# Cosine-similarity attention, then expert mixtures and a state-space scan

A Trainium2 kernel in raw Bass, and a series of changes to it. Each change is traced through the code, then its result is given.

`attention` runs eight passes of 32 slots, two heads to a pass, followed by a tail; `heads` calls each engine's `slot` function in the same slot order. In a slot the tensor engine writes scores into SC and weighted values into OP, and prepares the next head by projecting into M0 and transposing through M1, two banks that it shares with the output products and output transposes. ScalarE takes the exponentials and copies projections and transposes out of PSUM, VectorE does the normalization side and adds the output products to `t["x"]`, and GpSimd does powers, low parts and divisions. Semaphores that count calls order every producer, reader and buffer reuse, with counts computed from the slot tables. `mixtures` then sorts tokens by expert with indirect DMAs, runs the expert products tile by tile, gathers the results and runs a state scan between the two layers.

## The inputs

The reference program's inputs, by name, type and shape:

~~~text
L0_attn_x: float32 [2, 1024, 128]
L0_attn_w_q: float32 [128, 1024]
L0_attn_w_kv: float32 [128, 2048]
L0_attn_w_out: float32 [1024, 128]
L0_attn_b_out: float32 [128]
L0_attn_scale: float32 [1, 16, 1, 1]
L0_ffn_gate_w: float32 [8, 128]
L0_ffn_wg: float32 [8, 512, 128]
L0_ffn_wu: float32 [8, 512, 128]
L0_ffn_wd: float32 [8, 128, 512]
L1_attn_a_log: float32 [128, 16]
L1_attn_b: float32 [128, 16]
L1_attn_c: float32 [128, 16]
L1_attn_dt_w: float32 [128, 128]
L1_attn_dt_b: float32 [128]
L1_attn_conv_w: float32 [128, 1, 3]
L1_attn_conv_b: float32 [128]
L1_ffn_router_w: float32 [8, 128]
L1_ffn_w_fc: float32 [8, 512, 128]
L1_ffn_w_proj: float32 [8, 128, 512]
L1_ffn_shared_fc: float32 [512, 128]
L1_ffn_shared_proj: float32 [128, 512]
~~~

## The kernel

This version passes the check below. Parts that the changes do not touch are left out, as marked.

~~~python
import concourse.bass as bass
from concourse import mybir
from contextlib import ExitStack
F32 = mybir.dt.float32
F16 = mybir.dt.float16
BF16 = mybir.dt.bfloat16
U32 = mybir.dt.uint32
ALU = mybir.AluOpType
ACT = mybir.ActivationFunctionType
AX = mybir.AxisListType.X
P = 128
B, S, D = 2, 1024, 128
T = B * S
NT = T // P
H, DH = 16, 64
QKV = 3 * DH
E = 8
FF = 512
NC = FF // P
DS = 16
EPS = 1e-5
def high(ap):
    return ap.bitcast(BF16)
def wait(eng, sem, count):
    if not isinstance(count, int) or count > 0:
        eng.wait_ge(sem, count)
SLOTS = 16
QW = 256
KT = 4
PB = 5
LAG = 3
PJ = 8
VW = 130
STK = 5 * DH
WCH = 4
TAIL = 32
RESIDUAL_AT = 14
GROUP_AT = (0, 3, 5, 7)
SUM_AT = (1, 4, 6, 8)
VALUE_AT = (1, 4, 9, 15)
VALUE_LOW_AT = (1, 4, 10, 15)
NORM_AT = (4, 6, 8, 10)
TURN_AT = (6, 8, 9, 10, 11, 12, 13, 14)
OUT_TURN_AT = (24, 28, 31, 32, 35, 36, 37, 41)
OUT_AT = (41, 44, 46, 50, 58, 60, 62, 63)
UP_HIGH_AT = (18, 26)
UP_LOW_AT = (20, 28)
def proj_slot(j):
    return GROUP_AT[j // 2] + j % 2
def tp_slot(j):
    return TURN_AT[j]
def at_slot(place, s, n=PJ):
    return next((j for j in range(n) if place(j) == s), None)
def before(place, s, n=PJ):
    return sum(place(j) < s for j in range(n))
def turn_slot(u):
    return OUT_TURN_AT[u]
def out_slot(u):
    return OUT_AT[u]
def out_unit(s, place):
    for back in (0, 1):
        if (u := at_slot(place, s + 2 * SLOTS * back)) is not None:
            return back, u
    return None
def out_before(s, place):
    return before(place, s) + before(place, s + 2 * SLOTS) - PJ
class Semaphores:
    def __init__(self, nc, tag):
        self.nc, self.tag, self.made = nc, tag, []
    def __call__(self, name):
        self.made.append(self.nc.alloc_semaphore(name=f"{name}_{self.tag}"))
        return self.made[-1]
    def end(self):
        self.nc.clear_and_free_semaphores(self.made)
        self.nc.all_engine_barrier()
# ... lines 76 to 98 left out
    def clear(self, eng):
        eng.memset(self.t["zero"][:, :], 0.0).then_inc(self.s_zero, 1)
# ... lines 101 to 126 left out
    def scalar(self, eng):
        eng.wait_ge(self.s_sum, 4)
        eng.activation(self.en[:, :], self.ab[:, :], ACT.Exp).then_inc(self.s_exp, 1)
        eng.wait_ge(self.s_exp, 1)
        eng.activation(self.ln[:, :], self.en[:, :], ACT.Ln, bias=1.0).then_inc(self.s_exp, 1)
def attention(nc, io, t):
    es = ExitStack()
    sem = Semaphores(nc, "at")
    def sb(name, shape, dt):
        return es.enter_context(nc.sbuf_tensor(name, shape, dt))
    def ps(name, shape, dt):
        return es.enter_context(nc.psum_tensor(name, shape, dt))
    with es:
        w_hi = sb("w_hi", [P, H * QKV], F16)
        w_lo = sb("w_lo", [P, H * QKV], F16)
        xT_hi = sb("xT_hi", [P, T], F16)
        xT_lo = sb("xT_lo", [P, T], F16)
        wo = sb("wo", [P, H // 2 * D], F32)
        esc = sb("esc", [P, H], F32)
        scl = sb("scl", [P, H], F32)
        cur_esc = sb("cur_esc", [P, 2], F32)
        cur_nesc = sb("cur_nesc", [P, 2], F32)
        raw = sb("raw", [P, 4, 4, QKV], F32)
        sq = sb("sq", [P, 2, 4, 2, DH], F32)
        ss = sb("ss", [P, 2, 4, 2], F32)
        rn = sb("rn", [P, 2, 4, 2], F32)
        nrm = sb("nrm", [P, 2, 4, 2, DH], F32)
        stk = sb("stk", [P, 4, 4, STK], F16)
        QK = sb("QK", [P, 2, 3, T], F16)
        V = sb("V", [P, 2, NT, VW], F16)
        Pr = sb("Pr", [P, PB, KT, QW], F32)
        Pl = sb("Pl", [P, PB, KT, QW], F16)
        rden = sb("rden", [P, 4, 2], F32)
        osum = sb("osum", [P, 2, 2, DH], F32)
        Ob = sb("Ob", [P, NT, 2 * DH], F32)
        OT = sb("OT", [P, PJ, 2, P], F32)
        half = t["half"]
        bout = sb("bout", [P, D], F32)
        w_f32 = QK[:, 1, :, :].rearrange("p k t -> p (k t)").bitcast(F32)
        xT_f32 = Pr[:, 0:2, :, :].rearrange("p a b c -> p (a b c)")
        ss2 = sb("ss2", [P, 2, 4, 2], F32)
        wst = sb("wst", [P, 2 * FF], F32)
        SC = [ps(f"SC{i}", [P, KT, QW], F32) for i in range(2)]
        OP = [ps(f"OP{i}", [P, 512], F32) for i in range(2)]
        M0 = ps("M0", [P, 512], F32)
        M1 = ps("M1", [P, 512], F32)
        s_loaded = {k: sem("s_ld_" + k) for k in ("x", "wo", "scl")}
        s_w_loaded = [sem(f"s_w_loaded{c}") for c in range(WCH)]
        s_x_loaded = [sem(f"s_x_loaded{m}") for m in range(2)]
        s_ones = sem("s_ones")
        s_w_high = sem("s_w_high")
        s_w_low = sem("s_w_low")
        s_x_high = sem("s_x_high")
        s_x_low = sem("s_x_low")
        s_scales = sem("s_scales")
        s_head_scale = sem("s_head_scale")
        s_scores = sem("s_scores")
        s_exps = sem("s_exps")
        s_low_probs = sem("s_low_probs")
        s_av_products = sem("s_av_products")
        s_av_read = sem("s_av_read")
        s_inverse_sums = sem("s_inverse_sums")
        s_projected = sem("s_projected")
        s_raw_read = sem("s_raw_read")
        s_squares = sem("s_squares")
        s_square_sums = sem("s_square_sums")
        s_clamped = sem("s_clamped")
        s_inverse_norms = sem("s_inverse_norms")
        s_normalized = sem("s_normalized")
        s_v_high = sem("s_v_high")
        s_v_low = sem("s_v_low")
        s_qk_high = sem("s_qk_high")
        s_k_copied = sem("s_k_copied")
        s_qk_low = sem("s_qk_low")
        s_turned = sem("s_turned")
        s_outputs = sem("s_outputs")
        s_out_turned = sem("s_out_turned")
        s_out_turned_read = sem("s_out_turned_read")
        s_out_product = sem("s_out_product")
        s_out_added = sem("s_out_added")
        s_residual = sem("s_residual")
        s_half = sem("s_half")
        s_up_loaded = sem("s_up_loaded")
        s_up_high = sem("s_up_high")
        s_up_low = sem("s_up_low")
        s_ident = sem("s_ident")
        s_turned_read_vector = sem("s_turned_read_vector")
        s_turned_read_scalar = sem("s_turned_read_scalar")
        constants = Constants(nc, t, io, sb, sem)
        block = es.enter_context(nc.Block())
        def heads(eng, emit, constants=None):
            for s in range(2 * SLOTS):
                emit(0, s)
            for i in range(1, H // 2):
                for s in range(2 * SLOTS):
                    emit(i, s)
            for s in range(TAIL):
                emit(H // 2, s)
                if s == SLOTS // 2 and constants:
                    constants(eng)
        def projection_bank(h, j):
            return OP[0] if isinstance(h, int) and h == 0 and j % 2 else M0
        def chunk(c):
            return slice(c * H * QKV // WCH, (c + 1) * H * QKV // WCH)
        def out_bank(i, u):
            return SC[0][:, 0, :] if isinstance(i, int) and i == H // 2 - 1 and u % 2 else M0[:, 0:2 * P]
        def ended(i):
            return isinstance(i, int) and i == H // 2
        def prepares(i, s):
            return not (isinstance(i, int) and 2 * i + s // SLOTS >= H - 1)
        def started(i, back):
            return not (isinstance(i, int) and i - back < 0)
        def exists(i, back):
            return started(i, back) and not (ended(i) and not back)
        @block.sync
        def _(eng):
            for c in range(WCH):
                eng.dma_start(w_f32[:, chunk(c)], io["wqkv"][:, chunk(c)]).then_inc(s_w_loaded[c], 16)
                if c == 0:
                    for m in range(2):
                        cs = slice(S * m, S * m + S)
                        eng.dma_start(xT_f32[:, cs], io["xT"][:, cs]).then_inc(s_x_loaded[m], 16)
                    eng.dma_start(scl[:, :], io["scale"].partition_broadcast(P)).then_inc(s_loaded["scl"], 16)
            eng.dma_start(wo[:, :], io["wout"]).then_inc(s_loaded["wo"], 16)
            eng.dma_start(t["x"][:, :, :], io["x"].rearrange("(t p) d -> p t d", p=P)).then_inc(s_loaded["x"], 16)
            eng.dma_start(bout[:, :], io["b_out"].partition_broadcast(P)).then_inc(s_loaded["x"], 16)
            constants.sync(eng)
            def load(i):
                wait(eng, s_up_low, 2 * i)
                eng.dma_start(wst[:, :], io["up0"][:, bass.ds(2 * FF * i, 2 * FF)]).then_inc(s_up_loaded, 16)
            for i in range(H // 2):
                load(i)
        @block.tensor
        def _(eng):
            ident16, ident32 = t["ident16"], t["ident32"]
            def m0_free(h, j, i, s, here=0):
                wait(eng, s_squares, 8 * h + j)
                wait(eng, s_out_added, 8 * i + out_before(s + here, out_slot))
            def m1_free(h, j, i, s, here=0):
                wait(eng, s_turned_read_vector, 4 if h else (j + 1) // 2)
                wait(eng, s_turned_read_scalar, 8 * h - 4 + j if h else j // 2)
                wait(eng, s_out_turned_read, 8 * i + out_before(s + here, turn_slot))
            def proj(h, j):
                for r in range(2):
                    tile = 2 * j + r
                    out = projection_bank(h, j)[:, QKV * r:QKV * r + QKV]
                    hi, lo = xT_hi[:, P * tile:P * tile + P], xT_lo[:, P * tile:P * tile + P]
                    wh, wl = w_hi[:, bass.ds(QKV * h, QKV)], w_lo[:, bass.ds(QKV * h, QKV)]
                    eng.matmul(out, hi, wh, start=True, stop=False)
                    eng.matmul(out, hi, wl, start=False, stop=False)
                    mm = eng.matmul(out, lo, wh, start=False, stop=True)
                mm.then_inc(s_projected, 1)
            def transposes(h, j):
                g = j // 2
                wait(eng, s_qk_high, 4 * h + g + 1)
                wait(eng, s_k_copied, 4 * h + g + 1)
                wait(eng, s_qk_low, 4 * h + g + 1)
                m1 = M1[:, :].bitcast(F16)
                for kind in range(3):
                    at = (0, 2 * DH, 3 * DH)[kind]
                    for r in range(2):
                        mm = eng.transpose(m1[:, (2 * kind + r) * P:(2 * kind + r + 1) * P],
                                           stk[:, g, 2 * (j % 2) + r, at:at + P], ident16[:, :])
                mm.then_inc(s_turned, 1)
            def scores(i, s):
                n, h, b = 32 * i + s, 2 * i + s // SLOTS, s // SLOTS
                s %= SLOTS
                bat, q, kh = s // 8, s % 8 // 2, s % 2
                if s == 0:
                    wait(eng, s_turned_read_vector, 4)
                    wait(eng, s_turned_read_scalar, 8 * h + 4)
                wait(eng, s_exps, n - 1)
                for kt in range(KT):
                    key = bat * S + (kh * KT + kt) * P
                    rhs = QK[:, b, 0, bat * S + q * QW:bat * S + q * QW + QW]
                    out = SC[s % 2][:, kt, :]
                    eng.matmul(out, QK[:, b, 1, key:key + P], rhs, start=True, stop=False)
                    mm = eng.matmul(out, QK[:, b, 2, key:key + P], rhs, start=False, stop=True)
                mm.then_inc(s_scores, 1)
            def av(i, s):
# ... lines 307 to 316 left out
                for kt in range(KT):
                    tile = bat * 8 + kh * KT + kt
                    for r in range(2):
                        hi = high(Pr[:, n % PB, kt, P * r:P * r + P])[:, 1::2]
                        lo = Pl[:, n % PB, kt, P * r:P * r + P]
                        at = VW * r
                        first = kh == 0 and kt == 0 and r == 0
                        last = kh == 1 and kt == KT - 1 and r == 1
                        eng.matmul(OP[u % 2][:, at:at + 129], hi, V[:, b, tile, 0:129],
                                   start=first, stop=False, skip_group_check=True)
                        mm = eng.matmul(OP[u % 2][:, at:at + 65], lo, V[:, b, tile, 0:65],
                                        start=False, stop=last, skip_group_check=True)
                mm.then_inc(s_av_products, 1)
            def out_transposes(i, u):
                wait(eng, s_outputs, 16 * i + 8 + u + 1)
                for r in range(2):
                    mm = eng.transpose(M1[:, P * r:P * r + P], Ob[:, 2 * u + r, :], ident32[:, :])
                mm.then_inc(s_out_turned, 1)
            def out_product(i, u):
                wait(eng, s_out_turned_read, 8 * i + u + 1)
                for r in range(2):
                    mm = eng.matmul(out_bank(i, u)[:, P * r:P * r + P], OT[:, u, r, :],
                                    wo[:, bass.ds(D * i, D)], start=True, stop=True)
                mm.then_inc(s_out_product, 1)
            def slot(i, s):
                h, sh = 2 * i + s // SLOTS, s % SLOTS
                pj, tp = before(proj_slot, sh), before(tp_slot, sh)
                if not prepares(i, s):
                    pj, tp = (0, 0) if ended(i) or s >= SLOTS else (pj, tp)
                nh = H if not prepares(i, s) else h + 1
                if isinstance(i, int) and i == 0 and s == SLOTS:
                    eng.wait_ge(s_w_low, WCH)
                if not ended(i):
                    scores(i, s)
                if s >= LAG and not ended(i):
                    av(i, s - LAG)
                elif s < LAG and started(i, 1):
                    av(i - 1, s + 2 * SLOTS - LAG)
                if (x := out_unit(s, turn_slot)) and exists(i, x[0]):
                    m1_free(nh, tp, i, s)
                    out_transposes(i - x[0], x[1])
                if (x := out_unit(s, out_slot)) and exists(i, x[0]):
                    if ended(i):
                        wait(eng, s_exps, 2 * SLOTS * (H // 2))
                        wait(eng, s_out_added, 8 * i + out_before(s, out_slot) - 1)
                    else:
                        m0_free(nh, pj, i, s)
                    out_product(i - x[0], x[1])
                if prepares(i, s):
                    if (j := at_slot(proj_slot, sh)) is not None:
                        m0_free(h + 1, j, i, s, 1)
                        proj(h + 1, j)
                    if (j := at_slot(tp_slot, sh)) is not None:
                        m1_free(h + 1, j, i, s, 1)
                        transposes(h + 1, j)
            eng.wait_ge(s_w_low, 1)
            eng.wait_ge(s_ident, 4)
            for j in range(PJ):
                eng.wait_ge(s_x_low, j // (PJ // 2) + 1)
                wait(eng, s_squares, j - 1)
                proj(0, j)
            for j in range(PJ):
                m1_free(0, j, 0, 0)
                transposes(0, j)
            eng.wait_ge(s_loaded["wo"], 16)
            eng.wait_ge(s_squares, PJ)
            heads(eng, slot)
        @block.scalar
        def _(eng):
            def read_proj(h, hb, j):
                J, G, g, b = 8 * h + j, 4 * h + j // 2, j // 2, j // 2 % 2
                r = 2 * (j % 2)
                wait(eng, s_projected, J + 1)
                if j % 2 == 0:
                    wait(eng, s_normalized, G - 3)
                    wait(eng, s_v_low, G - 3)
                    wait(eng, s_square_sums, G - 1)
                m0 = projection_bank(h, j)[:, 0:2 * QKV].rearrange("p (r c) -> p r c", r=2)
                eng.activation(raw[:, g, r:r + 2, :], m0, ACT.Copy).then_inc(s_raw_read, 1)
                eng.activation(sq[:, b, r:r + 2, :, :], m0[:, :, 0:2 * DH].rearrange("p r (k d) -> p r k d", k=2),
                               ACT.Square).then_inc(s_squares, 1)
            def high_values(h, hb, g):
                wait(eng, s_raw_read, 8 * h + 2 * g + 2)
                wait(eng, s_av_products, SLOTS * (h - 1))
                eng.activation(V[:, hb, 4 * g:4 * g + 4, 0:DH], raw[:, g, :, 2 * DH:QKV], ACT.Copy).then_inc(
                    s_v_high, 1)
            def read_transposes(h, hb, j):
                wait(eng, s_turned, 8 * h + j + 1)
                eng.activation(QK[:, hb, :, 2 * P * j:2 * P * j + 2 * P],
                               M1[:, :].bitcast(F16)[:, 0:6 * P].rearrange("p (k c) -> p k c", k=3),
                               ACT.Copy).then_inc(s_turned_read_scalar, 1)
            def read_out_transposes(i, u):
                wait(eng, s_out_turned, 8 * i + u + 1)
                eng.activation(OT[:, u, :, :], M1[:, 0:2 * P].rearrange("p (r c) -> p r c", r=2), ACT.Copy).then_inc(
                    s_out_turned_read, 1)
            def exps(i, s):
                n, b = 32 * i + s, s // SLOTS
                if s % SLOTS == 0:
                    wait(eng, s_head_scale, 4 * i + 2 * b + 2)
                wait(eng, s_scores, n + 1)
                wait(eng, s_av_products, n - PB + 1)
                eng.activation(Pr[:, n % PB, :, :], SC[s % 2][:, :, :], ACT.Exp,
                               bias=cur_nesc[:, b:b + 1],
                               scale=cur_esc[:, b:b + 1]).then_inc(s_exps, 1)
            def slot(i, s):
                h, sh = 2 * i + s // SLOTS, s % SLOTS
                if isinstance(i, int) and i == 0 and s == TURN_AT[0]:
                    eng.wait_ge(s_w_low, WCH)
                if not ended(i):
                    exps(i, s)
                if (x := out_unit(s, turn_slot)) and exists(i, x[0]):
                    read_out_transposes(i - x[0], x[1])
                if prepares(i, s):
                    prepare(h + 1, (s // SLOTS + 1) % 2, sh)
                if s in UP_HIGH_AT and not ended(i):
                    high_up(i, UP_HIGH_AT.index(s))
            def high_up(i, c):
                wait(eng, s_up_loaded, 16 * i + 16)
                eng.activation(t["w0h"][:, bass.ds(2 * FF * i + FF * c, FF)], wst[:, FF * c:FF * c + FF],
                               ACT.Copy).then_inc(s_up_high, 1)
            def prepare(h, hb, s):
                if (j := at_slot(proj_slot, s)) is not None:
                    read_proj(h, hb, j)
                if (g := at_slot(VALUE_AT.__getitem__, s, 4)) is not None:
                    high_values(h, hb, g)
                if (j := at_slot(tp_slot, s)) is not None:
                    read_transposes(h, hb, j)
            for m in range(2):
# ... lines 445 to 461 left out
        def _(eng):
# ... lines 463 to 484 left out
            def copy_keys(h, hb, g):
                G, b = 4 * h + g, g % 2
                wait(eng, s_turned, 8 * (h - 1) + 2 * g + 2)
                eng.tensor_copy(stk[:, g, :, 4 * DH:5 * DH], nrm[:, b, :, 1, :]).then_inc(s_k_copied, 1)
            def read_transposes(h, hb, j):
                wait(eng, s_turned, 8 * h + j + 1)
                eng.tensor_copy(QK[:, hb, :, 2 * P * j:2 * P * j + 2 * P].bitcast(U32),
                                M1[:, 0:3 * P].bitcast(U32).rearrange("p (k c) -> p k c", k=3)).then_inc(
                                    s_turned_read_vector, 1)
# ... lines 494 to 500 left out
            def low_weights(c):
                eng.wait_ge(s_w_high, c + 1)
                eng.tensor_tensor(w_lo[:, chunk(c)], w_f32[:, chunk(c)], w_hi[:, chunk(c)],
                                  ALU.subtract).then_inc(s_w_low, 1)
            def start_residual():
                eng.wait_ge(s_loaded["x"], 32)
                eng.tensor_tensor(t["x"][:, :, :], t["x"][:, :, :],
                                  bout[:, :].unsqueeze(1).to_broadcast([P, NT, D]), ALU.add).then_inc(s_residual, 1)
# ... lines 509 to 516 left out
            def add_out(i, u):
                wait(eng, s_out_product, 8 * i + u + 1)
                acc = t["x"][:, 2 * u:2 * u + 2, :]
                eng.tensor_tensor(acc, acc, out_bank(i, u).rearrange("p (r c) -> p r c", r=2),
                                  ALU.add).then_inc(s_out_added, 1)
            def head_scale(b, h):
                wait(eng, s_exps, SLOTS * (h - 1))
                eng.tensor_copy(cur_esc[:, b:b + 1], esc[:, bass.ds(h, 1)]).then_inc(s_head_scale, 1)
                eng.tensor_scalar(cur_nesc[:, b:b + 1], esc[:, bass.ds(h, 1)], -1.0, None, ALU.mult).then_inc(
                    s_head_scale, 1)
            def prepare(h, hb, s):
                if s == 0:
                    head_scale(hb, h)
                if (g := at_slot(NORM_AT.__getitem__, s, 4)) is not None:
                    normalize(h, hb, g)
                    high_parts(h, hb, g)
                    copy_keys(h, hb, g)
                if (g := at_slot(SUM_AT.__getitem__, s, 4)) is not None:
                    square_sums(h, hb, g)
            def slot(i, s):
                h, sh = 2 * i + s // SLOTS, s % SLOTS
                if not ended(i):
                    low_probs(i, s)
                if isinstance(i, int) and i == 0:
                    if s == RESIDUAL_AT:
                        start_residual()
                if (x := out_unit(s, out_slot)) and exists(i, x[0]):
                    if isinstance(i, int) and i < 2:
                        eng.wait_ge(s_residual, 1)
                    add_out(i - x[0], x[1])
                if prepares(i, s):
                    prepare(h + 1, (s // SLOTS + 1) % 2, sh)
                if s % 2 == 0:
                    if s >= 4 and not ended(i):
                        read_out(i, s - 4)
                    elif s < 4 and started(i, 1):
                        read_out(i - 1, s + 2 * SLOTS - 4)
                if s in UP_LOW_AT and not ended(i):
                    low_up(i, UP_LOW_AT.index(s))
            def low_up(i, c):
                wait(eng, s_up_high, 2 * i + c + 1)
                at = bass.ds(2 * FF * i + FF * c, FF)
                eng.tensor_tensor(t["w0l"][:, at], wst[:, FF * c:FF * c + FF], t["w0h"][:, at],
                                  ALU.subtract).then_inc(s_up_low, 1)
# ... lines 561 to 565 left out
                cs = slice(S * m, S * m + S)
                eng.wait_ge(s_x_high, m + 1)
                eng.tensor_tensor(xT_lo[:, cs], xT_f32[:, cs], xT_hi[:, cs], ALU.subtract).then_inc(s_x_low, 1)
            eng.wait_ge(s_scales, 1)
            head_scale(0, 0)
            square_sums(0, 0, 0)
            for g in range(4):
                if g < 3:
                    square_sums(0, 0, g + 1)
                normalize(0, 0, g)
                high_parts(0, 0, g)
                copy_keys(0, 0, g)
                if g:
                    low_weights(g)
                    read_transposes(0, 0, 2 * (g - 1))
            read_transposes(0, 0, 6)
            heads(eng, slot, constants.vector)
        @block.gpsimd
        def _(eng):
            def divide(i, s):
                b, u = s // SLOTS, s % SLOTS // 2
                m = 16 * i + 8 * b + u
                wait(eng, s_av_read, m + 1)
                wait(eng, s_inverse_sums, m + 1)
                eng.tensor_tensor(Ob[:, 2 * u:2 * u + 2, DH * b:DH * b + DH], osum[:, u % 2, :, :],
                                  rden[:, u % 4, :].unsqueeze(2).to_broadcast([P, 2, DH]), ALU.mult).then_inc(
                                      s_outputs, 1)
            def inverse_norms(h, hb, g):
                G, b = 4 * h + g, g % 2
                wait(eng, s_clamped, G + 1)
                wait(eng, s_normalized, G - 1)
                eng.tensor_tensor(rn[:, b, :, :], ss2[:, b, :, :],
                                  half[:, 0:1].unsqueeze(2).to_broadcast([P, 4, 2]), ALU.pow).then_inc(s_inverse_norms, 1)
            def low_values(h, hb, g):
                G, b = 4 * h + g, g % 2
                wait(eng, s_raw_read, 8 * h + 2 * g + 2)
                wait(eng, s_v_high, G + 1)
                v = V[:, hb, 4 * g:4 * g + 4, :]
                eng.tensor_tensor(v[:, :, DH + 1:2 * DH + 1], raw[:, g, :, 2 * DH:QKV], v[:, :, 0:DH],
                                  ALU.subtract).then_inc(s_v_low, 1)
            def low_parts(h, hb, g):
                G, b = 4 * h + g, g % 2
                wait(eng, s_qk_high, G + 1)
                both = stk[:, g, :, 0:4 * DH].rearrange("p t (k x) -> p t k x", k=2)
                eng.tensor_tensor(both[:, :, :, DH:2 * DH], nrm[:, b, :, :, :], both[:, :, :, 0:DH],
                                  ALU.subtract).then_inc(s_qk_low, 1)
            def prepare(h, hb, s):
                if (g := at_slot(VALUE_LOW_AT.__getitem__, s, 4)) is not None:
                    low_values(h, hb, g)
                if (g := at_slot(NORM_AT.__getitem__, s, 4)) is not None:
                    low_parts(h, hb, g)
                if (g := at_slot(SUM_AT.__getitem__, s, 4)) is not None:
                    inverse_norms(h, hb, g)
            def slot(i, s):
                h, sh = 2 * i + s // SLOTS, s % SLOTS
                if prepares(i, s):
                    prepare(h + 1, (s // SLOTS + 1) % 2, sh)
                if s % 2 == 0:
                    if s >= 4 and not ended(i):
                        divide(i, s - 4)
                    elif s < 4 and started(i, 1):
                        divide(i - 1, s + 2 * SLOTS - 4)
            for m in (t["ident16"], t["ident32"]):
                eng.memset(m[:, :], 0.0).then_inc(s_ident, 1)
            eng.memset(half[:, :], -0.5).then_inc(s_half, 1)
            eng.wait_ge(s_ident, 2)
            for m in (t["ident16"], t["ident32"]):
                eng.affine_select(out=m[:, :], in_=m[:, :], compare_op=ALU.not_equal, fill=1.0, base=0,
                                  pattern=[[-1, P]], channel_multiplier=1).then_inc(s_ident, 1)
            constants.clear(eng)
            eng.wait_ge(s_half, 1)
            inverse_norms(0, 0, 0)
            for g in range(4):
                if g < 3:
                    inverse_norms(0, 0, g + 1)
                low_values(0, 0, g)
                low_parts(0, 0, g)
            heads(eng, slot, constants.gpsimd)
    sem.end()
TB = NT // B
TILES = 23
SORTED = TILES * P
LAG2 = 2
CHUNK = 6
CHUNKS = 4
HR = 3
YR = 8
NEA = 4
DT_MIN = 0.001
DT_RANGE = 0.1 - 0.001
SHARED_0 = 2 * TILES
SPARSE_2 = SHARED_0 + TB
SHARED_1 = SPARSE_2 + TILES
SPARSE_3 = SHARED_1 + TB
UNITS = SPARSE_3 + TILES
def sorted_tile(u):
    for phase, first in enumerate((0, TILES, SPARSE_2, SPARSE_3)):
        if first <= u < first + TILES:
            return phase, u - first
    return None
def sorted_before(u):
    return sum(sorted_tile(v) is not None for v in range(u))
def shared_tile(u):
    for b, first in enumerate((SHARED_0, SHARED_1)):
        if first <= u < first + TB:
            return b, u - first
    return None
def shared_before(u):
    return sum(shared_tile(v) is not None for v in range(u))
def chunk_tiles(c):
    return slice(CHUNK * c, min(CHUNK * c + CHUNK, TILES))
def mixtures(nc, io, t, out):
    es = ExitStack()
    sem = Semaphores(nc, "mx")
    with es:
        def sb(name, shape, dt):
            return es.enter_context(nc.sbuf_tensor(name, shape, dt))
# ... lines 683 to 721 left out
        AB = [es.enter_context(nc.psum_tensor(f"AB{i}", [P, 512], F32)) for i in range(2)]
        UB = [es.enter_context(nc.psum_tensor(f"UB{i}", [P, 512], F32)) for i in range(2)]
        YB = [es.enter_context(nc.psum_tensor(f"YB{i}", [P, 512], F32)) for i in range(2)]
        DB = es.enter_context(nc.psum_tensor("DB", [P, 512], F32))
        XB = es.enter_context(nc.psum_tensor("XB", [P, 512], F32))
# ... lines 727 to 750 left out
        def turn_bank(l, b, h):
            return (AB if (l, b) == (1, 1) else UB if l == 2 else YB)[h]
        def route_bank(ph):
            return (DB, XB, UB[0], UB[0])[ph]
        @block.sync
        def _(eng):
            def load(ph, c):
                J = TILES * ph
                js = chunk_tiles(c)
                eng.wait_ge(s_scattered[ph], 16 * 2 * TB)
                wait(eng, s_sorted_turned, J - TILES + js.stop)
                rows = xs[ph % 2].rearrange("(j p) c -> p j c", p=P)
                eng.dma_start(xg[:, js, :], rows[:, js, :]).then_inc(s_sorted_loaded[c], 16)
            def store(ph, j):
                J = TILES * ph + j
                eng.wait_ge(s_down_read, J + 1)
                eng.dma_start(ys[ph % 2][P * j:P * j + P, :], yb[:, J % YR, :]).then_inc(s_y_stored[J % YR], 16)
            def store_out(b):
                n = 6 + b
                rows = out[b].rearrange("(t p) d -> p t d", p=P)
                for h in range(2):
                    eng.wait_ge(s_rows, TB * n + 4 * h + 4)
                    at = TB * b + 4 * h
                    eng.dma_start(rows[:, 4 * h:4 * h + 4, :], x[:, at:at + 4, :]).then_inc(s_out, 16)
            eng.dma_start(stage, io["up1"]).then_inc(s_w1_loaded, 16)
            eng.dma_start(wd1[:, :], io["wd1"]).then_inc(s_wd1_loaded, 16)
            for c in range(CHUNKS):
                load(0, c)
            for j in range(TILES):
                store(0, j)
                if j in (14, 17, 20):
                    load(1, (j - 14) // 3)
            load(1, 3)
            for j in range(TILES):
                store(1, j)
            for c in range(CHUNKS):
                load(2, c)
            for j in range(TILES):
                store(2, j)
            for c in range(CHUNKS):
                load(3, c)
            for j in range(TILES):
                store(3, j)
            for b in range(B):
                store_out(b)
            eng.wait_ge(s_out, 16 * 2 * B)
        @block.tensor
        def _(eng):
# ... lines 799 to 832 left out
            def sorted_turn(u):
                ph, j = sorted_tile(u)
                J = TILES * ph + j
# ... lines 836 to 856 left out
            def up_products(u):
                if sorted_tile(u):
# ... lines 859 to 861 left out
                    xh, xlo = xgT[:, u % HR, 0, :], xgT[:, u % HR, 1, :]
                else:
                    b, k = shared_tile(u)
                    l, first = 1, E * FF
# ... lines 866 to 889 left out
            def down_products(u):
                if sorted_tile(u):
                    l, first = sorted_tile(u)[0] // 2, weight_at[u]
                else:
                    l, first = 1, E * FF
                if l == 0:
                    eng.wait_ge(s_hidden, u + 1)
                else:
                    wait(eng, s_squared, u + 1 - 2 * TILES)
                if u == SHARED_0:
# ... lines 900 to 912 left out
            def state_products(b, n):
                N = DS * b + n
# ... lines 915 to 919 left out
                for k in range(TB):
                    mm = eng.matmul(YB[k // 4][:, P * (k % 4):P * (k % 4) + P], st[:, N % HR, P * k:P * k + P],
                                    diag[:, n, :], start=n == 0 and k % 4 == 0, stop=n == DS - 1 and k % 4 == 3,
                                    skip_group_check=True)
                mm.then_inc(s_state_products, 1)
# ... lines 925 to 951 left out
            for u in range(SHARED_0, UNITS + LAG2):
                if u + 1 < UNITS and sorted_tile(u + 1):
                    sorted_turn(u + 1)
                if u < UNITS:
# ... lines 956 to 968 left out
        def _(eng):
# ... lines 970 to 982 left out
            def split_high(ph):
                l, b = ph // 2, ph % 2
                eng.wait_ge(s_rows, TB * (4 * l + b) + TB)
                eng.activation(split[:, b, :, 0:D], x[:, TB * b:TB * b + TB, :], ACT.Copy).then_inc(s_split_high, 1)
            def weights(ph):
                b = ph % 2
                eng.wait_ge(s_differences, ph + 1)
                eng.activation(ex[:, b, :], df[:, b, :], ACT.Exp).then_inc(s_exp, 1)
            def w1_high(e):
                eng.wait_ge(s_w1_loaded, 16)
                eng.activation(w1h[:, FF * e:FF * e + FF], stage[:, FF * e:FF * e + FF], ACT.Copy).then_inc(s_w1_high, 1)
            def sorted_read(u):
                J = sorted_before(u)
# ... lines 996 to 1010 left out
            def down_read(u):
                J = sorted_before(u)
                eng.wait_ge(s_down_products, u + 1)
                wait(eng, s_y_stored[J % YR], 16 * (J // YR))
                eng.activation(yb[:, J % YR, :], DB[:, 0:D], ACT.Copy).then_inc(s_down_read, 1)
# ... lines 1016 to 1021 left out
            def decays(b, n):
                N = DS * b + n
# ... lines 1024 to 1062 left out
            for u in range(SHARED_0, UNITS + LAG2):
                if u + 1 < UNITS and sorted_tile(u + 1):
                    sorted_read(u + 1)
                if u < UNITS:
                    activate(u)
                if u >= SHARED_0 + LAG2 and sorted_tile(u - LAG2):
                    down_read(u - LAG2)
                if SHARED_0 <= u < SHARED_0 + 7:
# ... lines 1071 to 1084 left out
        def _(eng):
# ... lines 1086 to 1108 left out
            def split_low(ph):
                b = ph % 2
                eng.wait_ge(s_split_high, ph + 1)
                eng.tensor_tensor(split[:, b, :, D:2 * D], x[:, TB * b:TB * b + TB, :], split[:, b, :, 0:D],
                                  ALU.subtract).then_inc(s_split_low, 1)
# ... lines 1114 to 1176 left out
            def w1_low(e):
                eng.wait_ge(s_w1_high, e + 1)
                es_ = slice(FF * e, FF * e + FF)
                eng.tensor_tensor(w1l[:, es_], stage[:, es_], w1h[:, es_], ALU.subtract).then_inc(s_w1_low, 1)
            def diagonal(n):
                eng.tensor_scalar(diag[:, n, :], t["ident32"][:, :], t["bc"][:, n:n + 1], None, ALU.mult).then_inc(
                    s_diag, 1)
            def hidden(u):
                eng.wait_ge(s_activated, u + 1)
                eng.wait_ge(s_up_products, u + 1)
                wait(eng, s_down_products, u - HR + 1)
                eng.tensor_tensor(hid[:, u % HR, :], act[:, u % 2, :], UB[u % 2][:, :], ALU.mult).then_inc(s_hidden, 1)
# ... lines 1189 to 1205 left out
            def finish(ph):
                for h in range(2):
                    combine(ph, h)
                    statistics(ph // 2 * 2 + 1, ph % 2, (h,))
# ... lines 1210 to 1238 left out
            def scan(b, n):
                N = DS * b + n
# ... lines 1241 to 1308 left out
        def _(eng):
            def inverse_deviations(l, b):
                n = 2 * l + b
                for h in range(2):
                    hs = slice(4 * h, 4 * h + 4)
                    eng.wait_ge(s_ve, 2 * n + h + 1)
                    eng.tensor_tensor(rstd[:, b, hs], ve[:, b, hs], t["half"][:, 0:1].to_broadcast([P, 4]),
                                      ALU.pow).then_inc(s_rstd, 1)
            def scatter(ph, first=None):
                b = ph % 2
                eng.wait_ge(s_slots, ph + 1)
                eng.wait_ge(s_split_low, ph + 1)
                for k in range(2):
                    for i in range(TB):
                        if first is not None:
                            wait(eng, s_gate_products, first + TB * k + i)
                        eng.indirect_dma_start(
                            out=xs[b], out_offset=bass.IndirectOffsetOnAxis(ap=slots[:, b, k, i:i + 1], axis=0),
                            in_=split[:, b, i, :], in_offset=None).then_inc(s_scattered[ph], 16)
            def gather(ph, first=None):
                b = ph % 2
                for r in range(YR):
                    wait(eng, s_y_stored[r], 16 * len(range(r, TILES * ph + TILES, YR)))
                wait(eng, s_combined, 2 * TB * ph)
                for m in range(2 * TB):
                    h, k, i = m // TB, m % TB // 4, m // TB * 4 + m % 4
                    if first is not None:
                        wait(eng, s_gate_products, first + m)
                    eng.indirect_dma_start(
                        out=yg[:, k, i, :], out_offset=None, in_=ys[b],
                        in_offset=bass.IndirectOffsetOnAxis(ap=slots[:, b, k, i:i + 1], axis=0)).then_inc(
                            s_gathered[ph][h], 16)
            inverse_deviations(0, 0)
            inverse_deviations(0, 1)
            scatter(0)
            scatter(1, -3)
            gather(0, 27)
            inverse_deviations(1, 0)
            gather(1)
            inverse_deviations(1, 1)
            inverse_deviations(2, 0)
            scatter(2)
            inverse_deviations(2, 1)
            scatter(3, 69)
            gather(2, SPARSE_3 + 1)
            inverse_deviations(3, 0)
            gather(3)
            inverse_deviations(3, 1)
    sem.end()
def program(nc, io, out):
    ctx = ExitStack()
    with ctx:
        def sb(name, shape, dt):
            return ctx.enter_context(nc.sbuf_tensor(name, shape, dt))
        t = {
# ... lines 1364 to 1386 left out
            "xs": [nc.dram_tensor(f"xs{b}", (SORTED, 2 * D), F16).ap() for b in range(B)],
            "ys": [nc.dram_tensor(f"ys{b}", (SORTED, D), F32).ap() for b in range(B)],
# ... lines 1389 to 1391 left out
def layout(inputs):
    import numpy as np
    a = {k: np.asarray(v) for k, v in inputs.items()}
    x = a["L0_attn_x"].reshape(T, D)
    wq = a["L0_attn_w_q"].reshape(D, H, DH)
    wkv = a["L0_attn_w_kv"].reshape(D, 2, H, DH)
    def up(w):
        return w.transpose(2, 0, 1)
    def down(w):
        return w.reshape(-1, D, NC, P).transpose(3, 0, 2, 1).reshape(P, -1, NC * D)
# ... lines 1402 to 1425 left out
def kernel(**inputs):
    import numpy as np
    import concourse.bacc as bacc
    from concourse.bass_utils import run_bass_kernel_spmd as run
    nc = bacc.Bacc("TRN2", target_bir_lowering=False, num_devices=1)
    arrays = {f"in_{k}": v for k, v in layout(inputs).items()}
    io = {k[3:]: nc.dram_tensor(k, a.shape, mybir.dt.from_np(a.dtype), kind="ExternalInput").ap()
          for k, a in arrays.items()}
    out = nc.dram_tensor("out", (B, S, D), F32, kind="ExternalOutput").ap()
    program(nc, io, out)
    return run(nc, [arrays], core_ids=[0]).results[0]["out"]
~~~

## The check

Each version is built for the chip and then run in the instruction-level simulator with its race detector on. The run must end, and the outputs must be finite and agree with the reference within bounds. A version can fail by a data race (a PSUM bank conflict among them), a semaphore race, a deadlock, NaN or inf, wrong values, a read of memory that it has not written, or a refusal by the build. The simulator fills memory that was never written with NaN and refuses most reads of bytes that still belong to an earlier tile.

## Change 1, to the kernel above

~~~diff
--- before.py
+++ after.py
@@ -229,7 +229,7 @@
         def chunk(c):
             return slice(c * H * QKV // WCH, (c + 1) * H * QKV // WCH)
         def out_bank(i, u):
-            return SC[0][:, 0, :] if isinstance(i, int) and i == H // 2 - 1 and u % 2 else M0[:, 0:2 * P]
+            return SC[0][:, 0, :] if isinstance(i, int) and i == H // 2 - 1 and u % 2 else M0[:, 2 * P * (u % 2):2 * P * (u % 2) + 2 * P]
         def ended(i):
             return isinstance(i, int) and i == H // 2
         def prepares(i, s):
~~~

Where out_bank returns M0, it now gives columns 0 to 255 for even u and columns 256 to 511 for odd u. Two things are to be checked: whether the waits in m0_free keep out_product and proj off M0 columns still unread, now that odd units reach past column 255, and whether out_product and add_out name the same columns for every unit, the tail's SC[0] units included.

`m0_free` waits for counts of calls, `s_squares` for `8 * h + j` and `s_out_added` for `8 * i + out_before(s + here, out_slot)`; neither names a column. OUT_AT modulo 32 puts the previous pair's units at slots 9, 12, 14, 18, 26, 28, 30 and 31. Unit 3 at slot 18 of passes 1 to 6 has pj = 2, so both projections already issued for that head have been squared. The next `proj`, at slot 19, waits for 8 * (i - 1) + 4 additions, unit 3 included. Columns 256 to 383 are therefore read before either writer returns.

Tail unit 0 waits for only 55 additions. `out_transposes` of unit 7 stands before it in tail slot 9 and waits for 128 `s_outputs`. The last `divide` waits for `s_av_read` at 128, and the matching `read_out` stands in vector tail slot 2, behind pair 6's last `add_out`.

`out_product` and `add_out` both call `out_bank(i, u)`: 256 columns each time, in M0 ending at 511 for odd u. For i = 7 both take the 256 columns of `SC[0][:, 0, :]` for odd u.

Verdict: it passes the check.

Result: the version passed the check.

## Change 2, to the kernel above

~~~diff
--- before.py
+++ after.py
@@ -254,8 +254,10 @@
             def load(i):
                 wait(eng, s_up_low, 2 * i)
                 eng.dma_start(wst[:, :], io["up0"][:, bass.ds(2 * FF * i, 2 * FF)]).then_inc(s_up_loaded, 16)
-            for i in range(H // 2):
+            load(0)
+            with eng.Fori(1, H // 2 - 1) as i:
                 load(i)
+            load(H // 2 - 1)
         @block.tensor
         def _(eng):
             ident16, ident32 = t["ident16"], t["ident32"]
~~~

The sync engine's loads of io["up0"] into wst become load(0), a Fori loop over the middle indices, and load(H // 2 - 1). Two things are to be checked: whether wait and bass.ds take the loop's runtime i with the right s_up_low count and offset on each pass, and whether the three parts issue every load once, in order, so that s_up_loaded matches high_up's waits.

The helper `wait` skips a count only when it is an int not above zero, so the runtime `2 * i` goes to `eng.wait_ge`. `bass.ds(2 * FF * i, 2 * FF)` starts at column 1024 * i and always spans 1024 columns, the width of `wst`. `low_up` adds two to `s_up_low` per pass, so the count 2 * i is reached when both halves of pass i - 1 are done. Each `low_up` waits for its `high_up` through `s_up_high`, so both readers have left `wst` before the next load starts.

`load(0)` has count 0 and no wait. `Fori(1, H // 2 - 1)` covers i = 1 to 6, and `load(H // 2 - 1)` is i = 7 with a wait for 14: eight loads, each once and in order on the sync engine.

Load i brings `s_up_loaded` to 16 * i + 16, the number `high_up(i, c)` waits for. Load i + 1 starts only after that pass has consumed `wst`, so two loads never add to the semaphore together, and the chain of waits leads back to the unguarded `load(0)`.

Verdict: it passes the check.

Result: the version passed the check.

## Change 3, on top of change 2

~~~diff
--- before.py
+++ after.py
@@ -229,7 +229,7 @@
         def chunk(c):
             return slice(c * H * QKV // WCH, (c + 1) * H * QKV // WCH)
         def out_bank(i, u):
-            return SC[0][:, 0, :] if isinstance(i, int) and i == H // 2 - 1 and u % 2 else M0[:, 0:2 * P]
+            return SC[0][:, 0, :] if isinstance(i, int) and i == H // 2 - 1 and u % 2 else M0[:, 2 * P * (u % 2):2 * P * (u % 2) + 2 * P]
         def ended(i):
             return isinstance(i, int) and i == H // 2
         def prepares(i, s):
~~~

The M0 result of out_bank now depends on u % 2, with odd units in the upper 256 columns and even units in the lower 256. Two things are to be checked: whether s_squares and s_out_added still separate out_product from proj in M0, whose columns 256 to 383 both now use, and whether add_out reads the columns that out_product wrote for each i and u.

`proj` fills columns 0 to 383 of M0 and odd units fill 256 to 511. Before `out_product` in passes 1 to 7, `m0_free(nh, pj, i, s)` asks `s_squares` for every projection issued: pj is 8 at slots 12, 28 and 31 and 2 at slot 18, and from slot 16 of pass 7 nh = 16 asks for all 128, a wait that the tail's units follow. `s_squares` sits on the second of `read_proj`'s two M0 reads. Before `proj`, `s_out_added` must reach 8 * (i - 1) + 3 at slot 16, 8 * (i - 1) + 4 at slot 19, and 8 * i at slot 0 of pass i + 1. Each count covers every unit issued, so neither writer enters while the other's columns are unread.

`out_product`'s matmuls carry `start=True, stop=True` between whole `proj` calls. The written bits that a start clears across the bank, by the Trainium skill's PSUM page, belong to no open sum.

`out_product` and `add_out` take their columns from the same `out_bank(i, u)`. For i below 7 that is 256 columns from 0 or 256; for i = 7 odd u gives `SC[0][:, 0, :]` to both. `add_out` splits them into the two 128-column blocks written.

Verdict: it passes the check.

Result: the version passed the check.
